# A change to a kernel

A Trainium2 kernel in raw Bass. Each change is traced through the code before it is run; then its result is given, and at the end why.

## The inputs

From the reference program:

~~~python
kernel_name = 'mk_conv_attn_hybrid_d2_conv_nchw128_6d66e5'
~~~

The reference program's inputs, by name, type and shape:

~~~text
x: float32 [8, 128, 56, 56]
L0_conv_offset_w: float32 [18, 128, 3, 3]
L0_conv_offset_b: float32 [18]
L0_conv_conv_w: float32 [128, 128, 3, 3]
L1_attn_Wq: float32 [128, 128]
L1_attn_Wk: float32 [128, 128]
L1_attn_Wv: float32 [128, 128]
L1_ffn_gate_w: float32 [64, 128]
L1_ffn_gate_b: float32 [64]
L1_ffn_weight1: float32 [64, 129, 512]
L1_ffn_weight2: float32 [64, 513, 128]
~~~

## The kernel

This version passes the check below. Parts that the changes do not touch are left out, as marked.

~~~python
from contextlib import ExitStack
import numpy as np
import concourse.bass as bass
from concourse import mybir
F32 = mybir.dt.float32
I32 = mybir.dt.int32
U32 = mybir.dt.uint32
ALU = mybir.AluOpType
ACT = mybir.ActivationFunctionType
AXX = mybir.AxisListType.X
P = 128
B, C, H, W = 8, 128, 56, 56
N = H * W
TILES = -(-N // P)
NP = TILES * P
LAST = N - (TILES - 1) * P
HP, WP = H + 2, W + 2
TAPS = 9
E = 64
TOP = 8
HID = 512
SCALE = float(C) ** -0.5
GROUPS = 32
CHUNK = 512
LX = W + NP + W
ROWS = 2 * HP * WP
RING = 5
PIECES = 3
assert TILES % RING == 0 and TAPS == 3 * PIECES
ZEROED = 6 + RING
STATS = 7
NEG = -3.0e38
EPS = 1e-5
RSQRT_GUESS = float(0x5f3759df - (2 << 23))
OFFSETS_PER_STEP = 2
OFFSET_STEP0 = 4
STATS_STEP, NORM_STEP, INDEX_STEP = 1, 2, 18
def chunks_of(i):
    total = (i + 1) * P
    return [(k, min(CHUNK, total - k)) for k in range(0, total, CHUNK)]
def chunks_before(i):
    return sum(len(chunks_of(t)) for t in range(i))
ALL_CHUNKS = chunks_before(TILES)
class Signal:
    def __init__(self, sem, per_image, unit=1, before=0):
        self.sem, self.per, self.unit, self.primed = sem, per_image, unit, before * unit + 1
    def at(self, image, n):
        return image * (self.per * self.unit) + (n * self.unit + self.primed)
class Link:
    def __init__(self, eng, count):
        self.eng, self.count, self.n, self.image = eng, count, 0, 0
    def start(self, image):
        self.image, self.n = image, 0
    def __call__(self, ins):
        ins.then_inc(self.count.sem, 1)
        self.n += 1
        self.eng.wait_ge(self.count.sem, self.count.at(self.image, self.n))
def hold(eng, held):
    eng.sem_inc(held, 1)
def hybrid_kernel(nc, x_cm, x_tok, off_w, off_b, conv_w, wq, wk, wv, gate_w, gate_b, w1, w2,
                  c_base, c_ident, c_mask, c_group, out):
    pair_table = [nc.dram_tensor(f"pair_table{r}", (ROWS, 2 * C), F32, kind="Internal").ap() for r in range(2)]
    t2_dram = nc.dram_tensor("t2_dram", (B, P, TILES, C), F32, kind="Internal").ap()
    pm_dram = nc.dram_tensor("pm_dram", (B, E, NP), F32, kind="Internal").ap()
    pooled_dram = nc.dram_tensor("pooled_dram", (B, E, C), F32, kind="Internal").ap()
    rz_dram = nc.dram_tensor("rz_dram", (B, E, 1), F32, kind="Internal").ap()
    with (
        nc.sbuf_tensor("b1_t", [P, E, 4], F32) as b1_t,
        nc.sbuf_tensor("b2", [E, C], F32) as b2,
        nc.sbuf_tensor("ident", [P, P], F32) as ident,
    ):
        first_part(nc, x_cm, x_tok, off_w, off_b, conv_w, wq, wk, wv, gate_w, gate_b, w1, w2, b1_t, b2, ident,
                   c_base, c_ident, c_mask, c_group, pair_table, t2_dram, pm_dram, pooled_dram, rz_dram)
        second_part(nc, w1, w2, b1_t, b2, ident, t2_dram, pm_dram, pooled_dram, rz_dram, out)
def first_part(nc, x_cm, x_tok, off_w, off_b, conv_w, wq, wk, wv, gate_w, gate_b, w1, w2, b1_t, b2, ident,
               c_base, c_ident, c_mask, c_group, pair_table, t2_dram, pm_dram, pooled_dram, rz_dram):
    with ExitStack() as ctx:
        def sb(name, shape, dt=F32):
            return ctx.enter_context(nc.sbuf_tensor(name, shape, dt))
        def psum(name, shape):
            return ctx.enter_context(nc.psum_tensor(name, shape, F32))
        def sem(name):
            return ctx.enter_context(nc.semaphore(name))
        def signal(name, per_image, unit=1, before=0):
            return Signal(sem(name), per_image, unit, before)
        mask = sb("mask", [P, CHUNK + P])
        group = sb("group", [P, P])
        base = sb("base", [P, TILES, 18])
        off_bias = sb("off_bias", [P, 18])
        gate_bias = sb("gate_bias", [E, 1])
        offw_t = sb("offw_t", [P, TAPS, 18])
        convw_t = sb("convw_t", [P, TAPS, P])
        wv_t = sb("wv_t", [P, P])
        wqk = sb("wqk", [P, P])
        gate_t = sb("gate_t", [P, E])
        xs = [sb(f"xs{d}", [P, LX]) for d in range(3)]
        bn = sb("bn", [P, STATS, 6])
        mv = sb("mv", [P, 2])
        gstat = sb("gstat", [P, 2])
        gvar = sb("gvar", [P, 13])
        rs_next = sb("rs_next", [P, 1])
        nb_next = sb("nb_next", [P, 2 * TAPS - 1])
        scratch = xs[1][:, W:W + 11 * TILES * TAPS]
        pos, qf, qi, tmp, fx1, eq, om = (
            scratch[:, a * TILES * TAPS:z * TILES * TAPS].rearrange("p (t k) -> p t k", t=TILES)
            for a, z in ((0, 2), (2, 4), (4, 6), (6, 8), (8, 9), (9, 10), (10, 11)))
        qi = qi.bitcast(I32)
        wa_next = sb("wa_next", [P, TILES, TAPS])
        wb_next = sb("wb_next", [P, TILES, TAPS])
# ... lines 110 to 146 left out
        bank_off = psum("bank_off", [P, 512])
# ... lines 148 to 150 left out
        bank_s = [psum(f"bank_s{r}", [P, 512]) for r in range(2)]
        bank_o = psum("bank_o", [P, 512])
        off_ps = bank_off[:, 0:TILES * 18].rearrange("p (t k) -> p t k", k=18)
# ... lines 154 to 158 left out
        weights_in, zeroed, border_in = sem("weights_in"), sem("zeroed"), sem("border_in")
# ... lines 160 to 163 left out
        for sig in gathered:
            sig.primed = 0
        xt_in = [signal(f"xt_in{r}", TILES // RING, 16) for r in range(RING)]
        t2_out = [signal(f"t2_out{r}", len(range(r, TILES, 3)), 16) for r in range(3)]
        route_out = signal("route_out", 3, 16)
        stats_done = signal("stats_done", 1)
        gstat_done = signal("gstat_done", 1)
        affine_done = signal("affine_done", 1)
        shifted = signal("shifted", 1)
        offsets_done = signal("offsets_done", 1)
        indexed = signal("indexed", 1)
        shift_mm = signal("shift_mm", 1)
        shift_ev = signal("shift_ev", 1)
        idx_copied = signal("idx_copied", 1)
        rs_copied = signal("rs_copied", 1)
        u_copied = signal("u_copied", 1)
        scaled = signal("scaled", TILES)
        sampled = signal("sampled", TILES * PIECES, before=PIECES * RING)
        smp_tp = signal("smp_tp", TILES * PIECES)
        smp_ev = signal("smp_ev", TILES * PIECES)
        conv_done = signal("conv_done", TILES)
        normed = signal("normed", TILES)
        xnt_tp = signal("xnt_tp", TILES)
        xnt_ev = signal("xnt_ev", TILES)
        proj_done = signal("proj_done", TILES)
        proj_ev = signal("proj_ev", TILES)
# ... lines 190 to 192 left out
        exp_done = signal("exp_done", TILES)
# ... lines 194 to 198 left out
        xft_ev = signal("xft_ev", TILES)
        logit_mm = signal("logit_mm", TILES)
        logit_ev = signal("logit_ev", TILES)
        lmax_done = signal("lmax_done", 1)
        lexp_done = signal("lexp_done", 1)
        chosen = signal("chosen", 1)
        rz_done = signal("rz_done", 1)
        PMG = -(-TILES // 8)
        pm_tp = signal("pm_tp", PMG)
        pm_ev = signal("pm_ev", PMG)
        pooled_mm = signal("pooled_mm", 1)
        pooled_ev = signal("pooled_ev", 1)
        RSQRT_LINKS = 8
        ADVE_STATS, ADVE_AFFINE, ADVE_INDEX = 2, 4 + RSQRT_LINKS, 24
        link_prep = signal("link_prep", ADVE_STATS + ADVE_AFFINE + ADVE_INDEX)
        link_norm = signal("link_norm", (3 + RSQRT_LINKS) * TILES)
        link_max = signal("link_max", TILES)
        link_norm2 = signal("link_norm2", (4 + RSQRT_LINKS) * TILES)
        link_route = signal("link_route", 3)
        link_xs = signal("link_xs", 2)
        ring_order = []
        for s in range(TILES + 3):
            if s < TILES:
                ring_order += [(smp_ev, PIECES * s + p) for p in range(PIECES)]
            if 0 <= s - 2 < TILES:
                ring_order += [(prob_ev, chunks_before(s - 2) + j) for j in range(len(chunks_of(s - 2)))]
        ring_at = {(sig is smp_ev, n): q for q, (sig, n) in enumerate(ring_order)}
        def ring_use(is_smp, n):
            return bank_t[ring_at[is_smp, n] % 2]
        def wait_ring(pe, b, is_smp, n):
            q = ring_at[is_smp, n]
            if q >= 2:
                sig, m = ring_order[q - 2]
                pe.wait_ge(sig.sem, sig.at(b, m + 1))
            else:
                for sig, per in ((smp_ev, TILES * PIECES), (prob_ev, ALL_CHUNKS)):
                    pe.wait_ge(sig.sem, sig.at(b, 0))
        block = ctx.enter_context(nc.Block())
        @block.sync
        def _(sp):
            for dst, src in ((ident[:], c_ident), (mask[:], c_mask), (group[:], c_group),
                             (base[:], c_base.rearrange("p (t k) -> p t k", k=18)),
                             (off_bias[:], off_b.unsqueeze(0).broadcast_to([P, 18])),
                             (gate_bias[:], gate_b.rearrange("(e a) -> e a", a=1)),
                             (raw_off, off_w.rearrange("o c a k -> o (c a k)")),
                             (raw_conv, conv_w.rearrange("o c a k -> o (c a k)")),
                             (vals[:, 0, :], wq), (vals[:, 1, :], wk), (vals[:, 2, :], wv),
                             (vals[0:E, 3, :], gate_w),
                             (b1_t[:], w1[:, C, :].rearrange("e (p j) -> p e j", j=4)),
                             (b2[:], w2[:, HID, :])):
                sp.dma_start(dst, src).then_inc(weights_in, 16)
            for sig in (x_in, table_in, route_out, *xt_in, *t2_out):
                sp.sem_inc(sig.sem, sig.primed)
            sp.wait_ge(zeroed, ZEROED)
            table = [t.rearrange("(v y x) (h c) -> v y x h c", v=2, y=HP, h=2) for t in pair_table]
            zero = prob[0][0:HP, 0:C]
            for rows in table:
                for v in range(2):
                    for h in range(2):
                        y0, x0 = (1, v) if h == 0 else (0, 1)
                        for y in [r for r in range(HP) if not y0 <= r < y0 + H]:
                            sp.dma_start(rows[v, y, :, h, :], zero).then_inc(border_in, 16)
                        for x in [r for r in range(WP) if not x0 <= r < x0 + W]:
                            sp.dma_start(rows[v, y0:y0 + H, x, h, :], zero[0:H, :]).then_inc(border_in, 16)
            def load_image(k, at, parity):
                sp.wait_ge(indexed.sem, indexed.at(k, 0))
                sp.dma_start(xs[1][:, W:W + N], x_cm[bass.ds(at, 1)].rearrange("a c n -> (a c) n"))\
                  .then_inc(x_in.sem, 16)
                src = x_tok[bass.ds(at * N, N)].rearrange("(y x) c -> y x c", x=W)
                for v in range(2):
                    for h in range(2):
                        y0, x0 = (1, v) if h == 0 else (0, 1)
                        sp.dma_start(table[parity][v, y0:y0 + H, x0:x0 + W, h, :], src).then_inc(table_in.sem, 16)
            load_image(0, 0, 0)
            with sp.Fori(0, B // 2) as half:
# ... lines 274 to 301 left out
            sp.wait_ge(route_out.sem, route_out.at(B, 0))
            for r in range(3):
                sp.wait_ge(t2_out[r].sem, t2_out[r].at(B, 0))
            sp.wait_ge(table_in.sem, table_in.at(B + 1, 0))
        @block.gpsimd
        def _(pool):
            pool.memset(prob[0][:], 0.0).then_inc(zeroed, 1)
            for d in range(3):
                pool.memset(xs[d][:], 0.0).then_inc(zeroed, 1)
            pool.memset(nb_next[:], 0.0).then_inc(zeroed, 1)
            pool.memset(logit[:], 0.0).then_inc(zeroed, 1)
            for t in xt:
                pool.memset(t[:], 0.0).then_inc(zeroed, 1)
            pool.sem_inc(idx_copied.sem, idx_copied.primed)
            pool.wait_ge(border_in, 16 * 32)
            with pool.Fori(0, B // 2) as half:
              for parity in range(2):
                b = half * 2 + parity
                pool.wait_ge(indexed.sem, indexed.at(b, 1))
                pool.wait_ge(sampled.sem, sampled.at(b, 0))
                hold(pool, held_pool)
                pool.tensor_copy(idx[:], idx_next[:]).then_inc(idx_copied.sem, 1)
                pool.wait_ge(idx_copied.sem, idx_copied.at(b, 1))
                pool.wait_ge(table_in.sem, table_in.at(b, 4))
                for i in range(TILES):
                    pool.wait_ge(sampled.sem, sampled.at(b, PIECES * (i - RING + 1)))
                    hold(pool, held_pool)
                    for n in range(TAPS):
                        pool.indirect_dma_start(
                            g[i % RING][:, n, :], None, pair_table[parity],
                            bass.IndirectOffsetOnAxis(ap=idx[:, i * TAPS + n:i * TAPS + n + 1], axis=0),
                        ).then_inc(gathered[i % RING].sem, 16)
        @block.scalar
        def _(act):
            for sig in (shifted, shift_ev, rs_copied, scaled, smp_ev, xnt_ev, proj_ev, exp_done,
                        xft_ev, logit_ev, lexp_done, pm_ev, link_xs):
                act.sem_inc(sig.sem, sig.primed)
            act.wait_ge(setup_mm, 1)
            act.activation(offw_t[:], bank_s[0][:, 0:TAPS * 18].rearrange("p (t k) -> p t k", k=18),
                           ACT.Copy).then_inc(setup_ev, 1)
            for n in range(TAPS):
                act.wait_ge(setup_mm, 2 + n)
                act.activation(convw_t[:, n, :], bank_t[n % 2][:, 0:P], ACT.Copy).then_inc(setup_ev, 1)
            act.wait_ge(setup_mm, 2 + TAPS)
            act.activation(wv_t[:], bank_s[1][:, 0:P], ACT.Copy).then_inc(setup_ev, 1)
            act.activation(gate_t[:], bank_s[1][:, P:P + E], ACT.Copy).then_inc(setup_ev, 1)
            act.activation(wqk[:], bank_s[1][:, 2 * P:3 * P], ACT.Copy).then_inc(setup_ev, 1)
            def shift_images(k):
                act.wait_ge(affine_done.sem, affine_done.at(k, 1))
                raw = xs[1][:, W:W + N].rearrange("p (y x) -> p y x", x=W)
                left = xs[0][:, W:W + N].rearrange("p (y x) -> p y x", x=W)
                right = xs[2][:, W:W + N].rearrange("p (y x) -> p y x", x=W)
                nb = nb_next[:, TAPS - 1:TAPS]
                act.activation(left[:, :, 1:W], raw[:, :, 0:W - 1], ACT.Identity, bias=nb,
                               scale=rs_next[:, 0:1]).then_inc(link_xs.sem, 1)
                act.activation(right[:, :, 0:W - 1], raw[:, :, 1:W], ACT.Identity, bias=nb,
                               scale=rs_next[:, 0:1]).then_inc(link_xs.sem, 1)
                act.wait_ge(link_xs.sem, link_xs.at(k, 2))
                act.activation(xs[1][:, W:W + N], xs[1][:, W:W + N], ACT.Identity, bias=nb,
                               scale=rs_next[:, 0:1]).then_inc(shifted.sem, 1)
            def scale_first(b, i):
                act.wait_ge(gathered[i % RING].sem, gathered[i % RING].at(b, TAPS * (i // RING + 1)))
                act.wait_ge(smp_tp.sem, smp_tp.at(b, PIECES * (i - 1) if i >= 2 else 0))
                if i == 0:
                    act.wait_ge(rs_copied.sem, rs_copied.at(b, 1))
                for n in range(TAPS):
                    last = act.activation(smp[i % 2][:, n, :], g[i % RING][:, n, 0:C], ACT.Copy,
                                          scale=wa[:, i, n:n + 1])
                last.then_inc(scaled.sem, 1)
            shift_images(0)
            with act.Fori(0, B) as b:
                act.wait_ge(indexed.sem, indexed.at(b, 1))
                act.wait_ge(smp_ev.sem, smp_ev.at(b, 0))
                act.wait_ge(scaled.sem, scaled.at(b, 0))
                act.activation(rs[:], rs_next[:], ACT.Copy)
                act.activation(wa[:], wa_next[:], ACT.Copy).then_inc(rs_copied.sem, 1)
                act.wait_ge(shift_mm.sem, shift_mm.at(b, 1))
                act.activation(shift[:], small_ps[0:TAPS, :], ACT.Copy).then_inc(shift_ev.sem, 1)
                scale_first(b, 0)
                for s in range(TILES + 3):
                    if s < TILES:
                        for p in range(PIECES):
                            q = PIECES * s + p
                            act.wait_ge(smp_tp.sem, smp_tp.at(b, q + 1))
                            last = act.activation(smp_t[p][:], ring_use(True, q)[:, 0:3 * P], ACT.Copy,
                                                  scale=rs[:, 0:1])
                            if p == PIECES - 1:
                                last = act.activation(u_t[s % 2][:], ring_use(True, q)[0:TAPS, 3 * P:], ACT.Copy)
                            last.then_inc(smp_ev.sem, 1)
                    if s + 1 < TILES:
                        scale_first(b, s + 1)
                    if s == NORM_STEP + 1:
                        shift_images(b + 1)
                    if s >= 3:
                        i = s - 3
                        act.wait_ge(xft_tp.sem, xft_tp.at(b, i + 1))
                        act.activation(xf_t[:], xft_ps, ACT.Copy).then_inc(xft_ev.sem, 1)
                        act.wait_ge(logit_mm.sem, logit_mm.at(b, i + 1))
                        if i == 0:
                            act.wait_ge(pm_tp.sem, pm_tp.at(b, 0))
                            act.wait_ge(route_out.sem, route_out.at(b, 0))
                        act.activation(logit[:, i * P:(i + 1) * P] if i < TILES - 1
                                       else logit[:, i * P:i * P + LAST],
                                       logit_ps if i < TILES - 1 else logit_ps[:, 0:LAST],
                                       ACT.Identity, bias=gate_bias[:, 0:1]).then_inc(logit_ev.sem, 1)
                    if s < TILES:
                        act.wait_ge(xnt_tp.sem, xnt_tp.at(b, s + 1))
                        act.activation(keys[:, s * P:(s + 1) * P], xnt_ps, ACT.Copy).then_inc(xnt_ev.sem, 1)
                        act.wait_ge(proj_done.sem, proj_done.at(b, s + 1))
                        act.activation(vals[:, s, :], val_ps, ACT.Copy)
                        act.activation(qt[s % 2][:], qt_ps, ACT.Copy, scale=SCALE).then_inc(proj_ev.sem, 1)
                    if 1 <= s <= TILES:
                        i = s - 1
                        act.wait_ge(max_done.sem, max_done.at(b, i + 1))
                        act.activation(prob[i % 2][:, 0:(i + 1) * P], prob[i % 2][:, 0:(i + 1) * P],
                                       ACT.Exp, bias=nmax[i % 2][:, 1:2],
                                       accum_out=total[i % 2][:, 0:1]).then_inc(exp_done.sem, 1)
                act.wait_ge(lmax_done.sem, lmax_done.at(b, 1))
                act.activation(logit[:, 0:N], logit[:, 0:N], ACT.Exp, bias=lmax[:, 1:2],
                               accum_out=zsum[:, 0:1]).then_inc(lexp_done.sem, 1)
                for q in range(PMG):
                    n = min(8, TILES - 8 * q)
                    act.wait_ge(pm_tp.sem, pm_tp.at(b, q + 1))
                    act.activation(pm_tok[:, 8 * q:8 * q + n, :],
                                   bank_s[q % 2][:, 0:n * E].rearrange("p (t e) -> p t e", e=E),
                                   ACT.Copy).then_inc(pm_ev.sem, 1)
        @block.vector
        def _(dve):
            for sig in (stats_done, affine_done, indexed, u_copied, sampled, normed, score_ev, max_done,
                        prob_ev, normed2, lmax_done, chosen, rz_done, pooled_ev, link_prep,
                        link_norm, link_max, link_norm2, link_route):
                dve.sem_inc(sig.sem, sig.primed)
            prep, norm = Link(dve, link_prep), Link(dve, link_norm)
            lmx, norm2, route = Link(dve, link_max), Link(dve, link_norm2), Link(dve, link_route)
            dve.wait_ge(weights_in, 16 * 14)
            for n in range(3):
                dve.memset(newton[:, n:n + 1], float(4 ** (3 - n)))
            dve.drain()
            def rsqrt(link, w, var):
                v, y, a = w[:, 8:11], w[:, 11:12], w[:, 12:13]
                link(dve.scalar_tensor_tensor(v, var.broadcast_to([P, 3]), EPS, newton[:], ALU.add, ALU.mult))
                link(dve.tensor_scalar(y.bitcast(I32), v[:, 2:3].bitcast(I32), -0.5, RSQRT_GUESS, ALU.mult, ALU.add))
                for n in range(3):
                    link(dve.scalar_tensor_tensor(a, y, v[:, n:n + 1], y, ALU.mult, ALU.mult))
                    link(dve.scalar_tensor_tensor(y, a, 3.0, y, ALU.subtract, ALU.mult, reverse0=(n == 0)))
                return y
            def layer_norm(link, src, dst, w):
                link(dve.bn_stats(w[:, 0:6], src))
                hold(dve, held_dve)
                link(dve.bn_aggr(w[:, 6:8], w[:, 0:6]))
                y = rsqrt(link, w, w[:, 7:8])
                return dve.tensor_scalar(dst, src, w[:, 6:7], y, ALU.subtract, ALU.mult)
            def image_stats(k):
                prep.start(k)
                dve.wait_ge(x_in.sem, x_in.at(k, 1))
                for c in range(STATS):
                    w = N // STATS
                    last = dve.bn_stats(bn[:, c, :], xs[1][:, W + c * w:W + (c + 1) * w])
                prep(last)
                dve.wait_ge(gstat_done.sem, gstat_done.at(k, 0))
                hold(dve, held_dve)
                prep(dve.bn_aggr(mv[:], bn[:].rearrange("p a k -> p (a k)")))
                dve.scalar_tensor_tensor(mv[:, 1:2], mv[:, 0:1], mv[:, 0:1], mv[:, 1:2], ALU.mult, ALU.add)\
                   .then_inc(stats_done.sem, 1)
            def affine(k):
                dve.wait_ge(gstat_done.sem, gstat_done.at(k, 1))
                prep(dve.tensor_copy(gstat[:], small_ps[:, 0:2]))
                prep(dve.scalar_tensor_tensor(gvar[:, 0:1], gstat[:, 0:1], gstat[:, 0:1], gstat[:, 1:2],
                                              ALU.mult, ALU.subtract))
                prep(dve.tensor_scalar(gvar[:, 1:2], gvar[:, 0:1], -1.0, None, ALU.mult))
                y = rsqrt(prep, gvar, gvar[:, 1:2])
                dve.wait_ge(shift_mm.sem, shift_mm.at(k, 0))
                dve.wait_ge(rs_copied.sem, rs_copied.at(k, 0))
                prep(dve.tensor_copy(rs_next[:], y))
                dve.scalar_tensor_tensor(nb_next[:, TAPS - 1:TAPS], gstat[:, 0:1], -1.0, rs_next[:],
                                         ALU.mult, ALU.mult).then_inc(affine_done.sem, 1)
# ... lines 478 to 529 left out
            with dve.Fori(0, B) as b:
# ... lines 531 to 597 left out
                route(dve.tensor_reduce(lmax[:, 0:1], logit[:, 0:N], AXX, ALU.max))
                dve.tensor_scalar(lmax[:, 1:2], lmax[:, 0:1], -1.0, None, ALU.mult).then_inc(lmax_done.sem, 1)
                dve.wait_ge(route_out.sem, route_out.at(b, 0))
                dve.wait_ge(lexp_done.sem, lexp_done.at(b, 1))
                dve.reciprocal(rz[:], zsum[:]).then_inc(rz_done.sem, 1)
                route(dve.max(top[:], logit[:, 0:N]))
# ... lines 604 to 606 left out
                dve.tensor_tensor(logit[:, 0:N], logit[:, 0:N], rest, ALU.subtract).then_inc(chosen.sem, 1)
                dve.wait_ge(pooled_mm.sem, pooled_mm.at(b, 1))
                dve.tensor_scalar(pooled[:], bank_o[0:E, 0:P], rz[:, 0:1], None, ALU.mult)\
                   .then_inc(pooled_ev.sem, 1)
        @block.tensor
        def _(pe):
            for sig in (gstat_done, offsets_done, shift_mm, smp_tp, conv_done, xnt_tp, proj_done,
                        scored, prob_tp, attended, xft_tp, logit_mm, pm_tp, pooled_mm):
                pe.sem_inc(sig.sem, sig.primed)
            pe.wait_ge(weights_in, 16 * 14)
            for n in range(TAPS):
                last = pe.transpose(bank_s[0][:, n * 18:(n + 1) * 18], raw_off.rearrange("o (c t) -> o c t", t=TAPS)[:, :, n], ident[0:18, 0:18])
            last.then_inc(setup_mm, 1)
            for n in range(TAPS):
                if n >= 2:
                    pe.wait_ge(setup_ev, n)
                pe.transpose(bank_t[n % 2][:, 0:P], raw_conv.rearrange("o (c t) -> o c t", t=TAPS)[:, :, n], ident[:]).then_inc(setup_mm, 1)
            pe.transpose(bank_s[1][:, 0:P], vals[:, 2, :], ident[:])
            pe.transpose(bank_s[1][:, P:P + E], vals[0:E, 3, :], ident[0:E, 0:E])
            pe.matmul(bank_s[1][:, 2 * P:3 * P], vals[:, 0, :], vals[:, 1, :],
                      start=True, stop=True).then_inc(setup_mm, 1)
            def group_stats(k):
                pe.wait_ge(stats_done.sem, stats_done.at(k, 1))
                pe.wait_ge(shift_ev.sem, shift_ev.at(k, 0))
                pe.matmul(small_ps[:, 0:2], group[:], mv[:], start=True, stop=True)\
                  .then_inc(gstat_done.sem, 1)
            def offsets(k, tiles):
                for i in tiles:
                    if i == 0:
                        pe.wait_ge(indexed.sem, indexed.at(k, 0))
                        pe.wait_ge(shifted.sem, shifted.at(k, 1))
                    for n in range(TAPS):
                        dy, dx = n // 3 - 1, n % 3
                        at = W + i * P + dy * W
                        last = pe.matmul(off_ps[:, i, :], xs[dx][:, at:at + P], offw_t[:, n, :],
                                         start=(n == 0), stop=(n == TAPS - 1))
                    if i == TILES - 1:
                        last.then_inc(offsets_done.sem, 1)
            pe.wait_ge(zeroed, ZEROED)
            group_stats(0)
            pe.wait_ge(setup_ev, 4 + TAPS)
            offsets(0, range(TILES))
            with pe.Fori(0, B) as b:
                pe.wait_ge(indexed.sem, indexed.at(b, 1))
                pe.wait_ge(normed.sem, normed.at(b, 0))
                for n in range(TAPS):
                    last = pe.matmul(small_ps[0:TAPS, :], nb_next[:, TAPS - 1 - n:2 * TAPS - 1 - n],
                                     convw_t[:, n, :], start=(n == 0), stop=(n == TAPS - 1))
                last.then_inc(shift_mm.sem, 1)
                for s in range(TILES + 3):
                    if s < TILES:
                        if s == 0:
                            pe.wait_ge(u_copied.sem, u_copied.at(b, 1))
                            pe.wait_ge(shift_ev.sem, shift_ev.at(b, 1))
                        def products(p):
                            pe.wait_ge(smp_ev.sem, smp_ev.at(b, PIECES * s + p + 1))
                            for n in range(3):
                                pe.matmul(conv_ps, smp_t[p][:, n * P:(n + 1) * P],
                                          convw_t[:, 3 * p + n, :], start=(p == 0 and n == 0), stop=False)
# ... lines 666 to 683 left out
                        pe.matmul(conv_ps, u_t[s % 2][:], shift[:], start=False, stop=True)\
                          .then_inc(conv_done.sem, 1)
                    if s >= 3:
                        i = s - 3
                        pe.wait_ge(normed2.sem, normed2.at(b, i + 1))
                        pe.wait_ge(proj_ev.sem, proj_ev.at(b, min(s, TILES)))
                        pe.wait_ge(logit_ev.sem, logit_ev.at(b, i))
                        pe.transpose(xft_ps, xf[:, i, :], ident[:]).then_inc(xft_tp.sem, 1)
                        pe.wait_ge(xft_ev.sem, xft_ev.at(b, i + 1))
                        pe.matmul(logit_ps, gate_t[:], xf_t[:], start=True, stop=True).then_inc(logit_mm.sem, 1)
                    if s == NORM_STEP:
                        pe.wait_ge(normed.sem, normed.at(b, s + 1))
                        group_stats(b + 1)
                    if s >= OFFSET_STEP0:
                        t0 = (s - OFFSET_STEP0) * OFFSETS_PER_STEP
                        offsets(b + 1, range(t0, min(t0 + OFFSETS_PER_STEP, TILES)))
                    if 1 <= s <= TILES:
                        i = s - 1
                        pe.wait_ge(proj_ev.sem, proj_ev.at(b, i + 1))
                        for j, (k0, w) in enumerate(chunks_of(i)):
                            q = chunks_before(i) + j
                            if q == 0:
                                pe.wait_ge(pm_ev.sem, pm_ev.at(b, 0))
                            pe.wait_ge(score_ev.sem, score_ev.at(b, max(q - 1, 0)))
                            pe.matmul(bank_s[q % 2][:, 0:w], qt[i % 2][:], keys[:, k0:k0 + w],
                                      start=True, stop=True).then_inc(scored.sem, 1)
                    if s < TILES:
                        pe.wait_ge(normed.sem, normed.at(b, s + 1))
                        pe.wait_ge(proj_ev.sem, proj_ev.at(b, s))
                        pe.wait_ge(logit_ev.sem, logit_ev.at(b, max(s - 2, 0)))
                        pe.transpose(xnt_ps, xn[s % 2][:], ident[:]).then_inc(xnt_tp.sem, 1)
                        pe.wait_ge(xnt_ev.sem, xnt_ev.at(b, s + 1))
# ... lines 716 to 763 left out
def second_part(nc, w1, w2, b1_t, b2, ident, t2_dram, pm_dram, pooled_dram, rz_dram, out):
    G = 4
    SLOTS = 4
    J = HID // P
    ROUNDS = E // (G * SLOTS)
    CH = [(k, min(CHUNK, N - k)) for k in range(0, N, CHUNK)]
    with ExitStack() as ctx:
        def sb(name, shape):
            return ctx.enter_context(nc.sbuf_tensor(name, shape, F32))
        def psum(name):
            return ctx.enter_context(nc.psum_tensor(name, [P, 512], F32))
        def sem(name):
            return ctx.enter_context(nc.semaphore(name))
        def signal(name, per_round, unit=1, before=0):
            return Signal(sem(name), per_round, unit, before)
# ... lines 779 to 813 left out
        def _(sp):
            sp.dma_start(pl[:], pooled_dram.rearrange("b e c -> (b e) c").rearrange("(a p) c -> p a c", p=P))\
              .then_inc(small_in, 16)
            sp.dma_start(rz[:], rz_dram.rearrange("b e a -> e (b a)"), allow_slow_non_contiguous=True).then_inc(small_in, 16)
            for sig in (*w_in, *image_in, *stored):
                sp.sem_inc(sig.sem, sig.primed)
            with sp.Fori(0, ROUNDS) as k:
                for r in range(SLOTS):
                    sp.wait_ge(outed.sem, outed.at(k, r + 1 - SLOTS))
                    e0 = k * (SLOTS * G) + r * G
                    sp.dma_start(w1s[r][:], w1[bass.ds(e0, G), 0:C, :].rearrange("e c h -> c e h"))\
                      .then_inc(w_in[r].sem, 16)
                    sp.dma_start(w2s[r][:].rearrange("p e j o -> p e (j o)"),
                                 w2[bass.ds(e0, G), 0:HID, :].rearrange("e (p j) o -> p e (j o)", j=J))\
                      .then_inc(w_in[r].sem, 16)
            with sp.Fori(0, B // 2) as k:
                for r in range(2):
                    sp.wait_ge(summed.sem, summed.at(k, 0) if r == 0 else summed.at(k, 0))
                    at = k * 2 + r
                    sp.dma_start(pm[r][:], pm_dram[bass.ds(at, 1)].rearrange("a e n -> (a e) n"))\
                      .then_inc(image_in[r].sem, 16)
                    sp.dma_start(t2[r][:], t2_dram[bass.ds(at, 1)].rearrange("a p t c -> (a p) t c"))\
                      .then_inc(image_in[r].sem, 16)
                for r in range(2):
                    at = k * 2 + r
                    n = len(CH) * (r + 1)
                    sp.wait_ge(res_d.sem, res_d.at(k, (n + 1) // 2))
                    hold(sp, held_sp)
                    sp.wait_ge(res_a.sem, res_a.at(k, n // 2))
                    sp.dma_start(out[bass.ds(at, 1)].rearrange("a c n -> (a c) n"), res[r][:])\
                      .then_inc(stored[r].sem, 16)
            for r in range(2):
                sp.wait_ge(stored[r].sem, stored[r].at(B // 2, 0))
        @block.scalar
        def _(act):
            for sig in (gelued, res_a):
                act.sem_inc(sig.sem, sig.primed)
            act.wait_ge(pooled_tp, 1)
            act.activation(pooled_t[:].rearrange("p b e -> p (b e)"), bank_r[0][:], ACT.Copy)\
               .then_inc(pooled_ev, 1)
            with act.Fori(0, ROUNDS) as k:
                for r in range(SLOTS):
                    act.wait_ge(hidden_b.sem, hidden_b.at(k, r + 1))
                    act.wait_ge(outed.sem, outed.at(k, r - 1))
                    act.activation(act_h[r % 2][:], pre[r % 2][:], ACT.Gelu).then_inc(gelued.sem, 1)
            with act.Fori(0, B // 2) as k:
                for r in range(2):
                    for j, (k0, w) in enumerate(CH):
                        q = r * len(CH) + j
                        if q % 2 == 1:
                            act.wait_ge(summed.sem, summed.at(k, q + 1))
                            act.wait_ge(stored[r].sem, stored[r].at(k, 0))
                            act.activation(res[r][:, k0:k0 + w], bank_r[q % 4][:, 0:w], ACT.Copy)\
                               .then_inc(res_a.sem, 1)
        @block.vector
        def _(dve):
            for sig in (hidden_b, out_ev, cur_done, res_d):
                dve.sem_inc(sig.sem, sig.primed)
            with dve.Fori(0, ROUNDS) as k:
                for r in range(SLOTS):
                    e0 = k * (SLOTS * G) + r * G
                    dve.wait_ge(hidden.sem, hidden.at(k, r + 1))
                    dve.wait_ge(gelued.sem, gelued.at(k, max(r - 1, 0)))
                    bias = b1_t[:, bass.ds(e0, G), :].unsqueeze(3).broadcast_to([P, G, J, B])
                    dve.tensor_tensor(pre[r % 2][:], bank_h[r % 2][:, 0:G * J * B]
                                      .rearrange("p (e j b) -> p e j b", e=G, j=J), bias, ALU.add)\
                       .then_inc(hidden_b.sem, 1)
                    dve.wait_ge(outed.sem, outed.at(k, r + 1))
                    dve.tensor_scalar(out_t[:, :, bass.ds(e0, G)],
                                      bank_y[r % 2][:, 0:G * B].rearrange("p (e b) -> p b e", e=G), 1.0, None,
                                      ALU.mult).then_inc(out_ev.sem, 1)
            dve.wait_ge(small_in, 32)
            for b in range(B):
                dve.wait_ge(out_tp, b // 4 + 1)
                dve.tensor_tensor(biased[:, b, :], bank_r[b // 4][0:E, (b % 4) * C:(b % 4 + 1) * C], b2[:],
                                  ALU.add).then_inc(out_b, 1)
            for b in range(B):
                dve.wait_ge(out_b, b + 1)
                dve.tensor_scalar(out_w[:, b, :], biased[:, b, :], rz[:, b:b + 1], None, ALU.mult)\
                   .then_inc(out_ready, 1)
            dve.wait_ge(out_ready, B)
            with dve.Fori(0, B // 2) as k:
                for r in range(2):
                    dve.wait_ge(summed.sem, summed.at(k, 0))
                    dve.wait_ge(out_ready, B)
                    dve.tensor_copy(out_cur[r][:].rearrange("e (a c) -> e a c", a=1),
                                    out_w[:, bass.ds(k * 2 + r, 1), :]).then_inc(cur_done.sem, 1)
                for r in range(2):
                    for j, (k0, w) in enumerate(CH):
                        q = r * len(CH) + j
                        if q % 2 == 0:
                            dve.wait_ge(summed.sem, summed.at(k, q + 1))
                            dve.wait_ge(stored[r].sem, stored[r].at(k, 0))
                            dve.tensor_copy(res[r][:, k0:k0 + w], bank_r[q % 4][:, 0:w]).then_inc(res_d.sem, 1)
# ... lines 908 to 967 left out
_WEIGHTS = ["L0_conv_offset_w", "L0_conv_offset_b", "L0_conv_conv_w", "L1_attn_Wq", "L1_attn_Wk", "L1_attn_Wv",
            "L1_ffn_gate_w", "L1_ffn_gate_b", "L1_ffn_weight1", "L1_ffn_weight2"]
def shape_constants():
    pixel = np.arange(TILES * P).reshape(TILES, P).T
    inside = pixel < N
    y = np.where(inside, pixel // W + 1, 1)
    x = np.where(inside, pixel % W + 1, 1)
    tap = np.arange(TAPS)
    base = np.concatenate([y[:, :, None] + (tap // 3 - 1), x[:, :, None] + (tap % 3 - 1)], axis=2)
    mask = np.zeros((P, CHUNK + P), np.float32)
    mask[:, CHUNK:] = np.where(np.arange(P)[None, :] > np.arange(P)[:, None], NEG, 0.0)
    of = np.arange(P) // (C // GROUPS)
    return [base.reshape(P, TILES * 18).astype(np.float32), np.eye(P, dtype=np.float32), mask,
            ((of[:, None] == of[None, :]) * (GROUPS / C)).astype(np.float32)]
def kernel(**inputs):
    import concourse.bacc as bacc
    from concourse.bass_utils import run_bass_kernel_spmd
    nc = bacc.Bacc("TRN2", target_bir_lowering=False, num_devices=1)
    x = np.ascontiguousarray(inputs["x"])
    given = [x.reshape(B, C, N), np.ascontiguousarray(x.transpose(0, 2, 3, 1)).reshape(B * N, C)]
    given += [np.ascontiguousarray(inputs[n]) for n in _WEIGHTS] + shape_constants()
    arrays, args = {}, []
    for i, a in enumerate(given):
        arrays[f"in_{i}_dram"] = a
        args.append(nc.dram_tensor(f"in_{i}_dram", a.shape, mybir.dt.from_np(a.dtype), kind="ExternalInput").ap())
    args.append(nc.dram_tensor("out_dram", (B, C, N), F32, kind="ExternalOutput").ap())
    hybrid_kernel(nc, *args)
    r = run_bass_kernel_spmd(nc, [arrays], core_ids=[0])
    return r.results[0]["out_dram"].reshape(B, C, H, W)
~~~

## The check

Each version is built for the chip and then run in the instruction-level simulator with its race detector on. The run must end, and the outputs must be finite and agree with the reference within bounds. A version can fail by a data race, a semaphore race, a deadlock, NaN or inf, wrong values, a read of memory that it has not written, or a refusal by the build. The simulator fills memory that was never written with NaN and refuses most reads of bytes that still belong to an earlier tile.

## Change 1, to the kernel above

~~~diff
--- before.py
+++ after.py
@@ -22,7 +22,10 @@
 SCALE = float(C) ** -0.5
 GROUPS = 32
 CHUNK = 512
-LX = W + NP + W
+ROWS_OFF = 8
+OFF_CHUNKS = H // ROWS_OFF
+OFF_W = ROWS_OFF * W
+OFF_COLS = 32
 ROWS = 2 * HP * WP
 RING = 5
 PIECES = 3
@@ -32,8 +35,8 @@
 NEG = -3.0e38
 EPS = 1e-5
 RSQRT_GUESS = float(0x5f3759df - (2 << 23))
-OFFSETS_PER_STEP = 2
 OFFSET_STEP0 = 4
+TURN_STEP0, TURNS_PER_STEP = 11, 5
 STATS_STEP, NORM_STEP, INDEX_STEP = 1, 2, 18
 def chunks_of(i):
     total = (i + 1) * P
@@ -58,7 +61,7 @@
 def hold(eng, held):
     eng.sem_inc(held, 1)
 def hybrid_kernel(nc, x_cm, x_tok, off_w, off_b, conv_w, wq, wk, wv, gate_w, gate_b, w1, w2,
-                  c_base, c_ident, c_mask, c_group, out):
+                  c_base, c_ident, c_mask, c_group, c_sel, out):
     pair_table = [nc.dram_tensor(f"pair_table{r}", (ROWS, 2 * C), F32, kind="Internal").ap() for r in range(2)]
     t2_dram = nc.dram_tensor("t2_dram", (B, P, TILES, C), F32, kind="Internal").ap()
     pm_dram = nc.dram_tensor("pm_dram", (B, E, NP), F32, kind="Internal").ap()
@@ -70,10 +73,10 @@
         nc.sbuf_tensor("ident", [P, P], F32) as ident,
     ):
         first_part(nc, x_cm, x_tok, off_w, off_b, conv_w, wq, wk, wv, gate_w, gate_b, w1, w2, b1_t, b2, ident,
-                   c_base, c_ident, c_mask, c_group, pair_table, t2_dram, pm_dram, pooled_dram, rz_dram)
+                   c_base, c_ident, c_mask, c_group, c_sel, pair_table, t2_dram, pm_dram, pooled_dram, rz_dram)
         second_part(nc, w1, w2, b1_t, b2, ident, t2_dram, pm_dram, pooled_dram, rz_dram, out)
 def first_part(nc, x_cm, x_tok, off_w, off_b, conv_w, wq, wk, wv, gate_w, gate_b, w1, w2, b1_t, b2, ident,
-               c_base, c_ident, c_mask, c_group, pair_table, t2_dram, pm_dram, pooled_dram, rz_dram):
+               c_base, c_ident, c_mask, c_group, c_sel, pair_table, t2_dram, pm_dram, pooled_dram, rz_dram):
     with ExitStack() as ctx:
         def sb(name, shape, dt=F32):
             return ctx.enter_context(nc.sbuf_tensor(name, shape, dt))
@@ -88,19 +91,22 @@
         base = sb("base", [P, TILES, 18])
         off_bias = sb("off_bias", [P, 18])
         gate_bias = sb("gate_bias", [E, 1])
-        offw_t = sb("offw_t", [P, TAPS, 18])
+        offw_t = sb("offw_t", [P, TAPS, OFF_COLS])
+        sel = sb("sel", [P, 18])
         convw_t = sb("convw_t", [P, TAPS, P])
         wv_t = sb("wv_t", [P, P])
         wqk = sb("wqk", [P, P])
         gate_t = sb("gate_t", [P, E])
-        xs = [sb(f"xs{d}", [P, LX]) for d in range(3)]
+        raw = sb("raw", [P, N])
+        xpad = sb("xpad", [P, HP * WP])
+        offs = sb("offs", [P, NP])
         bn = sb("bn", [P, STATS, 6])
         mv = sb("mv", [P, 2])
         gstat = sb("gstat", [P, 2])
         gvar = sb("gvar", [P, 13])
         rs_next = sb("rs_next", [P, 1])
         nb_next = sb("nb_next", [P, 2 * TAPS - 1])
-        scratch = xs[1][:, W:W + 11 * TILES * TAPS]
+        scratch = raw[:, 0:11 * TILES * TAPS]
         pos, qf, qi, tmp, fx1, eq, om = (
             scratch[:, a * TILES * TAPS:z * TILES * TAPS].rearrange("p (t k) -> p t k", t=TILES)
             for a, z in ((0, 2), (2, 4), (4, 6), (6, 8), (8, 9), (9, 10), (10, 11)))
@@ -170,6 +176,8 @@
         gstat_done = signal("gstat_done", 1)
         affine_done = signal("affine_done", 1)
         shifted = signal("shifted", 1)
+        off_mm = signal("off_mm", OFF_CHUNKS)
+        off_ev = signal("off_ev", OFF_CHUNKS)
         offsets_done = signal("offsets_done", 1)
         indexed = signal("indexed", 1)
         shift_mm = signal("shift_mm", 1)
@@ -215,7 +223,6 @@
         link_max = signal("link_max", TILES)
         link_norm2 = signal("link_norm2", (4 + RSQRT_LINKS) * TILES)
         link_route = signal("link_route", 3)
-        link_xs = signal("link_xs", 2)
         ring_order = []
         for s in range(TILES + 3):
             if s < TILES:
@@ -236,7 +243,7 @@
         block = ctx.enter_context(nc.Block())
         @block.sync
         def _(sp):
-            for dst, src in ((ident[:], c_ident), (mask[:], c_mask), (group[:], c_group),
+            for dst, src in ((ident[:], c_ident), (mask[:], c_mask), (group[:], c_group), (sel[:], c_sel),
                              (base[:], c_base.rearrange("p (t k) -> p t k", k=18)),
                              (off_bias[:], off_b.unsqueeze(0).broadcast_to([P, 18])),
                              (gate_bias[:], gate_b.rearrange("(e a) -> e a", a=1)),
@@ -262,7 +269,7 @@
                             sp.dma_start(rows[v, y0:y0 + H, x, h, :], zero[0:H, :]).then_inc(border_in, 16)
             def load_image(k, at, parity):
                 sp.wait_ge(indexed.sem, indexed.at(k, 0))
-                sp.dma_start(xs[1][:, W:W + N], x_cm[bass.ds(at, 1)].rearrange("a c n -> (a c) n"))\
+                sp.dma_start(raw[:], x_cm[bass.ds(at, 1)].rearrange("a c n -> (a c) n"))\
                   .then_inc(x_in.sem, 16)
                 src = x_tok[bass.ds(at * N, N)].rearrange("(y x) c -> y x c", x=W)
                 for v in range(2):
@@ -305,9 +312,10 @@
             sp.wait_ge(table_in.sem, table_in.at(B + 1, 0))
         @block.gpsimd
         def _(pool):
+            pool.memset(offw_t[:], 0.0).then_inc(zeroed, 1)
             pool.memset(prob[0][:], 0.0).then_inc(zeroed, 1)
-            for d in range(3):
-                pool.memset(xs[d][:], 0.0).then_inc(zeroed, 1)
+            pool.memset(xpad[:], 0.0).then_inc(zeroed, 1)
+            pool.memset(offs[:], 0.0).then_inc(zeroed, 1)
             pool.memset(nb_next[:], 0.0).then_inc(zeroed, 1)
             pool.memset(logit[:], 0.0).then_inc(zeroed, 1)
             for t in xt:
@@ -333,11 +341,12 @@
                         ).then_inc(gathered[i % RING].sem, 16)
         @block.scalar
         def _(act):
-            for sig in (shifted, shift_ev, rs_copied, scaled, smp_ev, xnt_ev, proj_ev, exp_done,
-                        xft_ev, logit_ev, lexp_done, pm_ev, link_xs):
+            for sig in (shifted, off_ev, shift_ev, rs_copied, scaled, smp_ev, xnt_ev, proj_ev, exp_done,
+                        xft_ev, logit_ev, lexp_done, pm_ev):
                 act.sem_inc(sig.sem, sig.primed)
             act.wait_ge(setup_mm, 1)
-            act.activation(offw_t[:], bank_s[0][:, 0:TAPS * 18].rearrange("p (t k) -> p t k", k=18),
+            act.wait_ge(zeroed, ZEROED)
+            act.activation(offw_t[:, :, 0:18], bank_s[0][:, 0:TAPS * 18].rearrange("p (t k) -> p t k", k=18),
                            ACT.Copy).then_inc(setup_ev, 1)
             for n in range(TAPS):
                 act.wait_ge(setup_mm, 2 + n)
@@ -346,19 +355,15 @@
             act.activation(wv_t[:], bank_s[1][:, 0:P], ACT.Copy).then_inc(setup_ev, 1)
             act.activation(gate_t[:], bank_s[1][:, P:P + E], ACT.Copy).then_inc(setup_ev, 1)
             act.activation(wqk[:], bank_s[1][:, 2 * P:3 * P], ACT.Copy).then_inc(setup_ev, 1)
-            def shift_images(k):
+            def pad_image(k):
                 act.wait_ge(affine_done.sem, affine_done.at(k, 1))
-                raw = xs[1][:, W:W + N].rearrange("p (y x) -> p y x", x=W)
-                left = xs[0][:, W:W + N].rearrange("p (y x) -> p y x", x=W)
-                right = xs[2][:, W:W + N].rearrange("p (y x) -> p y x", x=W)
-                nb = nb_next[:, TAPS - 1:TAPS]
-                act.activation(left[:, :, 1:W], raw[:, :, 0:W - 1], ACT.Identity, bias=nb,
-                               scale=rs_next[:, 0:1]).then_inc(link_xs.sem, 1)
-                act.activation(right[:, :, 0:W - 1], raw[:, :, 1:W], ACT.Identity, bias=nb,
-                               scale=rs_next[:, 0:1]).then_inc(link_xs.sem, 1)
-                act.wait_ge(link_xs.sem, link_xs.at(k, 2))
-                act.activation(xs[1][:, W:W + N], xs[1][:, W:W + N], ACT.Identity, bias=nb,
-                               scale=rs_next[:, 0:1]).then_inc(shifted.sem, 1)
+                act.activation(xpad[:].rearrange("p (y x) -> p y x", x=WP)[:, 1:1 + H, 1:1 + W],
+                               raw[:].rearrange("p (y x) -> p y x", x=W), ACT.Identity,
+                               bias=nb_next[:, TAPS - 1:TAPS], scale=rs_next[:, 0:1]).then_inc(shifted.sem, 1)
+            def keep_offsets(k, c):
+                act.wait_ge(off_mm.sem, off_mm.at(k, c + 1))
+                act.activation(offs[:, c * OFF_W:(c + 1) * OFF_W], bank_off[:, 0:OFF_W], ACT.Copy)\
+                   .then_inc(off_ev.sem, 1)
             def scale_first(b, i):
                 act.wait_ge(gathered[i % RING].sem, gathered[i % RING].at(b, TAPS * (i // RING + 1)))
                 act.wait_ge(smp_tp.sem, smp_tp.at(b, PIECES * (i - 1) if i >= 2 else 0))
@@ -368,7 +373,9 @@
                     last = act.activation(smp[i % 2][:, n, :], g[i % RING][:, n, 0:C], ACT.Copy,
                                           scale=wa[:, i, n:n + 1])
                 last.then_inc(scaled.sem, 1)
-            shift_images(0)
+            pad_image(0)
+            for c in range(OFF_CHUNKS):
+                keep_offsets(0, c)
             with act.Fori(0, B) as b:
                 act.wait_ge(indexed.sem, indexed.at(b, 1))
                 act.wait_ge(smp_ev.sem, smp_ev.at(b, 0))
@@ -391,7 +398,7 @@
                     if s + 1 < TILES:
                         scale_first(b, s + 1)
                     if s == NORM_STEP + 1:
-                        shift_images(b + 1)
+                        pad_image(b + 1)
                     if s >= 3:
                         i = s - 3
                         act.wait_ge(xft_tp.sem, xft_tp.at(b, i + 1))
@@ -404,6 +411,8 @@
                                        else logit[:, i * P:i * P + LAST],
                                        logit_ps if i < TILES - 1 else logit_ps[:, 0:LAST],
                                        ACT.Identity, bias=gate_bias[:, 0:1]).then_inc(logit_ev.sem, 1)
+                    if 0 <= s - OFFSET_STEP0 < OFF_CHUNKS:
+                        keep_offsets(b + 1, s - OFFSET_STEP0)
                     if s < TILES:
                         act.wait_ge(xnt_tp.sem, xnt_tp.at(b, s + 1))
                         act.activation(keys[:, s * P:(s + 1) * P], xnt_ps, ACT.Copy).then_inc(xnt_ev.sem, 1)
@@ -433,7 +442,7 @@
                 dve.sem_inc(sig.sem, sig.primed)
             prep, norm = Link(dve, link_prep), Link(dve, link_norm)
             lmx, norm2, route = Link(dve, link_max), Link(dve, link_norm2), Link(dve, link_route)
-            dve.wait_ge(weights_in, 16 * 14)
+            dve.wait_ge(weights_in, 16 * 15)
             for n in range(3):
                 dve.memset(newton[:, n:n + 1], float(4 ** (3 - n)))
             dve.drain()
@@ -456,7 +465,7 @@
                 dve.wait_ge(x_in.sem, x_in.at(k, 1))
                 for c in range(STATS):
                     w = N // STATS
-                    last = dve.bn_stats(bn[:, c, :], xs[1][:, W + c * w:W + (c + 1) * w])
+                    last = dve.bn_stats(bn[:, c, :], raw[:, c * w:(c + 1) * w])
                 prep(last)
                 dve.wait_ge(gstat_done.sem, gstat_done.at(k, 0))
                 hold(dve, held_dve)
@@ -610,10 +619,10 @@
                    .then_inc(pooled_ev.sem, 1)
         @block.tensor
         def _(pe):
-            for sig in (gstat_done, offsets_done, shift_mm, smp_tp, conv_done, xnt_tp, proj_done,
+            for sig in (gstat_done, off_mm, offsets_done, shift_mm, smp_tp, conv_done, xnt_tp, proj_done,
                         scored, prob_tp, attended, xft_tp, logit_mm, pm_tp, pooled_mm):
                 pe.sem_inc(sig.sem, sig.primed)
-            pe.wait_ge(weights_in, 16 * 14)
+            pe.wait_ge(weights_in, 16 * 15)
             for n in range(TAPS):
                 last = pe.transpose(bank_s[0][:, n * 18:(n + 1) * 18], raw_off.rearrange("o (c t) -> o c t", t=TAPS)[:, :, n], ident[0:18, 0:18])
             last.then_inc(setup_mm, 1)
@@ -630,22 +639,31 @@
                 pe.wait_ge(shift_ev.sem, shift_ev.at(k, 0))
                 pe.matmul(small_ps[:, 0:2], group[:], mv[:], start=True, stop=True)\
                   .then_inc(gstat_done.sem, 1)
-            def offsets(k, tiles):
+            def offsets(k, c):
+                if c == 0:
+                    pe.wait_ge(indexed.sem, indexed.at(k, 0))
+                    pe.wait_ge(shifted.sem, shifted.at(k, 1))
+                pe.wait_ge(off_ev.sem, off_ev.at(k, c))
+                rows = xpad[:].rearrange("p (y x) -> p y x", x=WP)
+                for n in range(TAPS):
+                    y, x, q = c * ROWS_OFF + n // 3, n % 3, n % 4
+                    last = pe.matmul(bank_off[q * OFF_COLS:(q + 1) * OFF_COLS, 0:OFF_W]
+                                     .rearrange("o (y x) -> o y x", x=W), offw_t[:, n, :],
+                                     rows[:, y:y + ROWS_OFF, x:x + W], start=(n < 4), stop=(n + 4 >= TAPS))
+                last.then_inc(off_mm.sem, 1)
+            def turn_offsets(k, tiles):
+                if tiles[0] == 0:
+                    pe.wait_ge(off_ev.sem, off_ev.at(k, OFF_CHUNKS))
                 for i in tiles:
-                    if i == 0:
-                        pe.wait_ge(indexed.sem, indexed.at(k, 0))
-                        pe.wait_ge(shifted.sem, shifted.at(k, 1))
-                    for n in range(TAPS):
-                        dy, dx = n // 3 - 1, n % 3
-                        at = W + i * P + dy * W
-                        last = pe.matmul(off_ps[:, i, :], xs[dx][:, at:at + P], offw_t[:, n, :],
-                                         start=(n == 0), stop=(n == TAPS - 1))
-                    if i == TILES - 1:
-                        last.then_inc(offsets_done.sem, 1)
+                    last = pe.matmul(off_ps[:, i, :], offs[:, i * P:(i + 1) * P], sel[:], start=True, stop=True)
+                if tiles[-1] == TILES - 1:
+                    last.then_inc(offsets_done.sem, 1)
             pe.wait_ge(zeroed, ZEROED)
             group_stats(0)
             pe.wait_ge(setup_ev, 4 + TAPS)
-            offsets(0, range(TILES))
+            for c in range(OFF_CHUNKS):
+                offsets(0, c)
+            turn_offsets(0, range(TILES))
             with pe.Fori(0, B) as b:
                 pe.wait_ge(indexed.sem, indexed.at(b, 1))
                 pe.wait_ge(normed.sem, normed.at(b, 0))
@@ -694,9 +712,11 @@
                     if s == NORM_STEP:
                         pe.wait_ge(normed.sem, normed.at(b, s + 1))
                         group_stats(b + 1)
-                    if s >= OFFSET_STEP0:
-                        t0 = (s - OFFSET_STEP0) * OFFSETS_PER_STEP
-                        offsets(b + 1, range(t0, min(t0 + OFFSETS_PER_STEP, TILES)))
+                    if 0 <= s - OFFSET_STEP0 < OFF_CHUNKS:
+                        offsets(b + 1, s - OFFSET_STEP0)
+                    if 0 <= s - TURN_STEP0 < TILES // TURNS_PER_STEP:
+                        t0 = (s - TURN_STEP0) * TURNS_PER_STEP
+                        turn_offsets(b + 1, range(t0, t0 + TURNS_PER_STEP))
                     if 1 <= s <= TILES:
                         i = s - 1
                         pe.wait_ge(proj_ev.sem, proj_ev.at(b, i + 1))
@@ -977,8 +997,9 @@
     mask = np.zeros((P, CHUNK + P), np.float32)
     mask[:, CHUNK:] = np.where(np.arange(P)[None, :] > np.arange(P)[:, None], NEG, 0.0)
     of = np.arange(P) // (C // GROUPS)
+    sel = (np.arange(P)[:, None] % OFF_COLS == np.arange(18)[None, :]).astype(np.float32)
     return [base.reshape(P, TILES * 18).astype(np.float32), np.eye(P, dtype=np.float32), mask,
-            ((of[:, None] == of[None, :]) * (GROUPS / C)).astype(np.float32)]
+            ((of[:, None] == of[None, :]) * (GROUPS / C)).astype(np.float32), sel]
 def kernel(**inputs):
     import concourse.bacc as bacc
     from concourse.bass_utils import run_bass_kernel_spmd
~~~

### Trace

**Step 1. The diff, hunk by hunk.**
- Constants: `LX` and `OFFSETS_PER_STEP` go; `ROWS_OFF=8`, `OFF_CHUNKS=7`, `OFF_W=448`, `OFF_COLS=32`, `TURN_STEP0=11`, `TURNS_PER_STEP=5` come.
- Signatures: `c_sel` is added before `out` and passed on.
- SBUF: `offw_t` becomes [128,9,32]; `sel` [128,18], `raw` [128,3136], `xpad` [128,3364] and `offs` [128,3200] replace the three `xs`; `scratch` moves onto `raw`.
- Semaphores: `off_mm` and `off_ev` come, `link_xs` goes.
- Sync: one more weight DMA; the image load goes to `raw`.
- Pool: memsets of `offw_t`, `xpad`, `offs` replace those of `xs`.
- Scalar: a wait on `zeroed`; `pad_image` and `keep_offsets` replace `shift_images`.
- Vector: `bn_stats` reads `raw`; the weights wait is 16*15.
- Tensor: `offsets` per chunk of 8 rows into four quadrants of `bank_off`, then `turn_offsets` into `off_ps`.
- Host: `sel` is appended to the constants.

**Step 2. Counts and arguments.** The memsets are `offw_t`, `prob[0]`, `xpad`, `offs`, `nb_next`, `logit`, plus five `xt`: 11 = `ZEROED = 6 + RING`. The DMA list held 14 entries and now holds 15, which matches both waits of 16*15. `shape_constants` returns base, ident, mask, group, sel, the parameter order. `setup_ev` still receives 1 + 9 + 3 = 13, the value of `4 + TAPS`.

**Step 3. Space.** The old `xs` took 3 * 3312 * 4 = 39744 bytes per partition. The new buffers take 12544 + 13456 + 12800 = 38800, and `offw_t` grows by 504 and `sel` adds 72, in all 39376. The total shrinks. `scratch` needs 2475 elements of the 3136 in `raw`.

**Step 4. Are the matmul operands legal?** For c=0, n=0: output `bank_off[0:32, 0:448]` viewed [32,8,56], stationary [128,32], moving `rows[:, 0:8, 0:56]` of pitch 58. That is 448 columns, below 512, in one bank. For n=3 the output starts at partition 96, which the Trainium skill on TensorE allows as a column tile start (0/32/64/96). For c=6, n=8: y = 48+2 = 50, rows 50..57 of 58; x = 2, columns 2..57. In bounds. All operands are fp32.

**Step 5. Do the open groups in one bank destroy each other?** Quadrant 0 gets taps 0, 4, 8; quadrant 1 gets 1, 5; quadrant 2 gets 2, 6; quadrant 3 gets 3, 7. `start=(n < 4)` is true exactly on each quadrant's first tap, and `stop=(n + 4 >= TAPS)` on n=5..8, each quadrant's last. The Trainium skill on PSUM states that a first matmul clears bits for its bank and the quadrants written, and that groups in different quadrants are independent. Taps 1 to 3 therefore leave quadrant 0 alone. All four use the full 128 rows, so no two row tiles meet in the bank.

**Step 6. Is one increment on n=8 enough for all quadrants?** `last.then_inc(off_mm.sem, 1)` sits on a quadrant 0 matmul, while n=5,6,7 wrote the others. The Trainium skill on TensorE says matmuls complete in program order even across tiles and that a single increment on the last is sound. The Scalar read of all 128 partitions is covered.

**Step 7. Values.** Output pixel (y,x) with tap (n//3, n%3) reads padded (y+n//3, x+n%3); `pad_image` puts the image at 1:57, so this is the 3x3 window. Chunk c lands at `offs[:, 448c:448c+448]`, the flat pixel index. `sel[p,j]` is 1 where p%32 == j, so the turn sums the four quadrants into [pixel,18], the old layout. Columns 18..31 of `offw_t` stay zero from the memset. Pixels 3136..3199 of `offs` are zero, so the last tile's padding stays finite.

**Step 8. First writes.** The `offw_t` memset precedes Scalar's partial write by `act.wait_ge(zeroed, ZEROED)`. The same wait covers the borders of `xpad` and the tail of `offs`; Tensor has its own `zeroed` wait. Pool issues these memsets before any wait of its own, so Scalar's new wait can end.

**Step 9. Bank and buffer reuse between chunks.** c=0 waits `off_ev.at(k,0)` = 7k+1, the primed value at k=0. c=3 waits 7k+4, after three evictions. `keep_offsets(k,c)` waits `off_mm.at(k,c+1)`. Each semaphore is incremented only by its own engine, including priming. The turn waits `off_ev.at(k,7)` before it writes `off_ps` in the same bank, so it meets no Scalar read. The next image's c=0 waits `indexed.at(k,0)`, after Vector consumed `off_ps`. The index routine's own lines are left out; the diff keeps its `offsets_done` interface.

**Step 10. Overwrites across images.** `raw`: Scalar reads it in `pad_image`, whose `shifted` Tensor awaits before the offsets; `offsets_done` follows, and behind it the scratch writes. The next load waits `indexed`. `xpad`: Scalar writes image b+1 at s=3 after `indexed.at(b,1)`, thus after the previous offsets' reads. `offs`: the write at s=4 likewise follows the previous turns through `indexed.at(b,1)`. Dropping the `link_xs` wait loses nothing, since no in-place pass after shifted reads remains.

**Step 11. Can the engines block each other?** Tensor at s=4 needs `shifted` (Scalar s=3) and c=0. Scalar at s=4 has passed the xft and logit pair that Tensor issues before `offsets`, then waits `off_mm`; Tensor gives it without needing Scalar's later step-4 work. At s=7, c=3 needs eviction 2 from Scalar s=6. At s=10, c=6 ends; turns run at s=11..15, tiles 0..24, and `offsets_done` fires at s=15, earlier than the old s=16, before `INDEX_STEP = 18`. The prologue runs chunk and eviction alternately on the two engines, then the turn, after `pad_image(0)`, and closes too. Lines 666 to 683 are left out, but they precede this point as before.

**Step 12. Does `bank_off` hold anything else?** The printed view uses columns 0:450 on all partitions, and chunks write 0:448, a subset. Lines 148 to 150 and 154 to 158 are left out; the touched range does not widen.

**Step 13. Weighing.** No fault was found. The riskiest new access is Scalar's full-partition read of `bank_off` behind four interleaved groups; it is closed by `start=(n < 4)` per quadrant and `last.then_inc(off_mm.sem, 1)`. The remaining doubt lies in how the builder takes a column tile at partition 96 and in the index lines left out. The forecast is a pass.

Verdict before the run: it passes the check (chance of passing: 87 in 100).

### Result

The version passed the check. It also gave the right result on a Trainium2 chip.

## Why change 1 passed

A near version deadlocked:

~~~text
DeadlockException: Deadlock detected!
simulate(): machine quiescent with 12 timeline(s) still parked — deadlock:
  Core 0: PE waits for ACT, ACT waits for PE.
  The program has branches, so an instruction said to be still to come may never run.
  Core 0: PE is stuck at I-8217 (Matmult, kernel.py:711): xft_ev (Sem157) is 2 and must be >= 3. ACT I-2843 (Activation, kernel.py:407) adds 1 on each pass of its loop, and ACT is stuck in that loop at I-2898; 24 more instructions would add to it.
[cut]
~~~

From that version to this one:

~~~diff
--- before.py
+++ after.py
@@ -400,6 +400,4 @@
                     if s == NORM_STEP + 1:
                         pad_image(b + 1)
-                    if 0 <= s - OFFSET_STEP0 < OFF_CHUNKS:
-                        keep_offsets(b + 1, s - OFFSET_STEP0)
                     if s >= 3:
                         i = s - 3
@@ -414,4 +412,6 @@
                                        logit_ps if i < TILES - 1 else logit_ps[:, 0:LAST],
                                        ACT.Identity, bias=gate_bias[:, 0:1]).then_inc(logit_ev.sem, 1)
+                    if 0 <= s - OFFSET_STEP0 < OFF_CHUNKS:
+                        keep_offsets(b + 1, s - OFFSET_STEP0)
                     if s < TILES:
                         act.wait_ge(xnt_tp.sem, xnt_tp.at(b, s + 1))
~~~

The order of work inside one step had to agree on both engines. For s from 4 to 10 Tensor issues the xft transpose, waits `xft_ev`, issues the logit matmul, and only afterwards calls `offsets(b + 1, s - OFFSET_STEP0)`, whose last matmul raises `off_mm`. Scalar must therefore serve `xft_ev` before it waits for `off_mm`. The passing version does: `keep_offsets(b + 1, s - OFFSET_STEP0)` stands after the `s >= 3` block.

In the near version it stood before that block. At b=0, s=4, Scalar waits `off_mm.at(1, 1)` = 7 + 1 + 1 = 9, which only image 1's chunk 0 can supply. Tensor stands earlier, at `pe.wait_ge(xft_ev.sem, xft_ev.at(b, i + 1))` with i=1, a threshold of 3. The message gives exactly that: `xft_ev` is 2 and must be >= 3, PE waits for ACT and ACT for PE. The part of it shown does not name Scalar's wait; the `off_mm` wait follows from the moved lines.

The rule, from the code and the message: each engine works through its instructions in order, so a wait placed ahead of the increment its partner needs first closes a cycle.

The chip gave the right result for the passing version. The near version on a chip is not run; the circular wait would likely hang there too.

The trace in hindsight. Step 11 decided it: it places Scalar's xft and logit work before its `off_mm` wait at s=4, the very order that the near version broke. The closing step names the read of `bank_off` as riskiest, though the near run broke on the issue order that step 11 had already closed.

The result settles the doubts about the column tile at partition 96, and about the index lines, for this version. Steps 9 and 10 leaned on left-out index lines for the reads of `off_ps` and the writes to `scratch`; step 11 on the unprinted Tensor lines; step 12 on the unprinted bank lines.

To carry over. When a change adds a two-engine handshake to a step that already holds another, list both engines' waits and increments in issue order for the first step where both are active, and check that neither waits for the new one before serving the old one that its partner needs first.
